# A change to a kernel

A Trainium2 kernel in raw Bass for eight cores. Each change is traced through the code before it is run; then its result is given, and at the end why.

## The inputs

From the reference program:

~~~python
kernel_name = 'mk_seq_postln_d1_jaxref_1024_b1b399'
~~~

The reference program's inputs, by name, type and shape, before any split over the cores:

~~~text
L0_attn_x: float32 [4, 4096, 1024]
L0_attn_ln1_g: float32 [1024]
L0_attn_ln1_b: float32 [1024]
L0_attn_wq: float32 [1024, 1024]
L0_attn_wk: float32 [1024, 1024]
L0_attn_wv: float32 [1024, 1024]
L0_attn_wo: float32 [1024, 1024]
L0_attn_bo: float32 [1024]
L0_attn_ln2_g: float32 [1024]
L0_attn_ln2_b: float32 [1024]
L0_attn_w_ff1: float32 [1024, 4096]
L0_attn_b_ff1: float32 [4096]
L0_attn_w_ff2: float32 [4096, 1024]
L0_attn_b_ff2: float32 [1024]
L0_attn_w_d: float32 [1024, 1024]
L0_attn_b_d: float32 [1024]
L0_ffn_w_gate: int32 [3072, 1024]
L0_ffn_w_up: int32 [3072, 1024]
L0_ffn_w_down: int32 [1024, 3072]
~~~

## The kernel

This version passes the check below. Parts that the changes do not touch are left out, as marked.

~~~python
import numpy as np
import ml_dtypes
from contextlib import ExitStack
import concourse.bass as bass
import concourse.mybir as mybir
from concourse.bass_utils import run_bass_kernel_spmd
F32 = mybir.dt.float32
BF16 = mybir.dt.bfloat16
I32 = mybir.dt.int32
AF = mybir.ActivationFunctionType
ALU = mybir.AluOpType
AX = mybir.AxisListType
BF = ml_dtypes.bfloat16
D = 1024
# ... lines 15 to 18 left out
KB = 1024
# ... lines 20 to 32 left out
    def at(self, event):
        return self, self.value[event]
# ... lines 35 to 38 left out
    def wait_ge(self, sig, value):
        if self.passed.get(sig.name, 0) < value:
            self.passed[sig.name] = value
            self.e.wait_ge(sig.sem, value)
def build_nc():
# ... lines 44 to 47 left out
    wq_d = nc.dram_tensor("wq", [128, 8192], F32, kind="ExternalInput")
    wv_d = nc.dram_tensor("wv", [128, 8192], F32, kind="ExternalInput")
    wo_d = nc.dram_tensor("wo", [128, 8192], F32, kind="ExternalInput")
    f1_d = nc.dram_tensor("wff1", [4 * 128, 8192], F32, kind="ExternalInput")
    f2_d = nc.dram_tensor("wff2", [4 * 128, 8192], F32, kind="ExternalInput")
    wd_d = nc.dram_tensor("wdd", [128, 8192], F32, kind="ExternalInput")
    wg_d = nc.dram_tensor("wgT", [3 * 128, 8192], BF16, kind="ExternalInput")
    wu_d = nc.dram_tensor("wuT", [3 * 128, 8192], BF16, kind="ExternalInput")
    wn_d = nc.dram_tensor("wdT", [3 * 128, 8192], BF16, kind="ExternalInput")
    bias_d = nc.dram_tensor("bias", [3 * 128, D], F32, kind="ExternalInput")
# ... lines 58 to 61 left out
    def at(name, cols, dtype, off):
        return nc.alloc_sbuf_tensor_at(name, [128, cols], dtype, offset=base + off)
    oR, oT, oS3, oS4, oS0, oS1, oS2, oG, oXA, oBI, oM = [
# ... lines 65 to 74 left out
    S = {k: at("S%d" % k, 8192, BF16, o)
         for k, o in ((0, oS0), (1, oS1), (2, oS2), (3, oS3), (4, oS4))}
    HT = [at("HT%d" % k, 4096, BF16, oG + 8 * KB * k) for k in range(2)]
    CT = at("CT", 2048, BF16, oXA)
    xh2 = at("xh2", 8192, BF16, oS0)
    GB = [at("GB%d" % k, 4096, BF16, oG + 8 * KB * k) for k in range(2)]
    qn = at("qn", 2048, BF16, oXA)
    Sbc = at("Sbc", 1024, F32, oXA + 4 * KB)
# ... lines 83 to 91 stand in the diff
    qc = at("qc", 1024, F32, oS2 + 12 * KB)
    ED = at("ED", 1024, F32, oS0)
    CC = at("CC", 1024, F32, oS0 + 4 * KB)
    WX = at("WX", 6144, BF16, oXA)
    WG = [at("WG%d" % k, 4096, BF16, o) for k, o in enumerate((oS4, oS1))]
    WU = [at("WU%d" % k, 4096, BF16, o + 8 * KB) for k, o in enumerate((oS4, oS1))]
    WN = [at("WN%d" % k, 4096, BF16, o) for k, o in enumerate((oS0 + 8 * KB, oS3))]
# ... lines 99 to 107 left out
    P = [PS[:, k * 1024:(k + 1) * 1024] for k in range(4)]
    def bank(b, k=1):
        return PS[:, b * 512:(b + k) * 512]
    ident = pv[:, 66:130].bitcast(BF16)
    b1col = lambda c: b1b[:, c:c + 1]
    pcol = lambda o, c: pv[:, o + c:o + c + 1]
    G1, G2, B2, BF1, B1, CEPS = 0, 8, 16, 24, 56, 64
    lcol = lambda L, k: ln[:, 24 * (L % 8) + k:24 * (L % 8) + k + 1]
    MU, VAR, NM, RS, SH, TMP = 12, 13, 14, 15, 16, 17
# ... lines 117 to 133 left out
    wk4 = S[0][:, :].rearrange("p (q c n) -> p q c n", q=4, c=8)
    gs = lambda c, hf: T[:, c * 2048 + hf * 1024:c * 2048 + hf * 1024 + 512]
# ... lines 136 to 142 stand in the diff
    UNITS = [(k, k // 4, k % 4) for k in range(8)]
    PRODS = [(k, q, m) for k in range(8) for q in range(2) for m in range(2)]
    bM1, bM3, bM4, bM5, bM2, bM7, bM6 = 2, 3, 4, 5, 6, 6, 7
    def tok(p, j, l):
        o = p * 1024 + l * 512
        return T[:, :].rearrange("p (c n) -> p c n", c=8)[:, 4 * j:4 * j + 4, o:o + 512]
# ... lines 149 to 154 left out
        return (WG, WU)[m][k % 2][:, :].rearrange("p (c n) -> p c n", c=8)[
            :, 4 * j:4 * j + 4, o:o + 128]
# ... lines 157 to 162 stand in the diff
        i, l = hc // 2, t // 4
        return gview(k)[:, i, hc % 2, l ^ i, (t % 4) * 128:(t % 4) * 128 + 128]
    two = lambda a: a.rearrange("p (x n) -> p x n", x=2)
# ... lines 166 to 198 left out
    cwpair = {0: (0, 1), 1: (2, 0), 2: (1, 2), 3: (0, 1)}
    prot = [1, 3, 2, 0]
# ... lines 201 to 225 stand in the diff
        return Signal(nc, es, "d_" + name, events, 16)
    d_pv, d_ones, d_bo, d_bf2, d_bd = [dsig(k) for k in ("pv", "ones", "bo", "bf2", "bd")]
    d_xa = [dsig("xa%d" % k, (k, k + 8)) for k in range(8)]
# ... lines 229 to 237 stand in the diff
    d_xu = {k: dsig("xu%d" % k, (8 + k,)) for k in (2, 3)}
    d_xt = [dsig("xt%d" % k, range(12 + k, 32, 4)) for k in range(4)]
    d_qt = [dsig("qt%d" % k, range(16 + k, 28, 2)) for k in range(2)] + \
        [dsig("qt%d" % k, (26 + k,)) for k in range(2, 6)]
    d_row = [dsig("row%d" % i, ("xc", "h2", "x3")) for i in range(16)]
# ... lines 243 to 262 left out
    v_ct = sig("v_ct", range(8))
    v_cw = sig("v_cw", (1, 3, 5, 7))
# ... lines 265 to 271 stand in the diff
    p_s_order = v_r.events
# ... lines 273 to 281 stand in the diff
    LTALL = [72 + t for t in range(6)]
    a_ln, a_rs = sig("a_ln", list(range(48)) + list(range(64, 72)) + LTALL + [78]), \
# ... lines 284 to 291 left out
    a_sh = sig("a_sh", list(range(32, 48)) + list(range(64, 72)) + LTALL)
# ... lines 293 to 304 stand in the diff
    a_t = sig("a_t", ["nm", "sq", "lv", "rs", "sh", "y"])
# ... lines 306 to 313 stand in the diff
    p_kq, p_k = sig("p_kq", KQ), sig("p_k", range(4, 32))
# ... lines 315 to 318 left out
    p_bw = sig("p_bw", (0,))
# ... lines 320 to 331 stand in the diff
        if u == 0:
# ... lines 333 to 340 left out
    def tensor_program(e):
        pe = Engine(e)
        free = {}
        def take(*banks):
            for b in banks:
                if b in free:
                    pe.wait_ge(*free[b])
        trb = [0]
        def transpose_tile(j):
            for hb in range(2):
# ... lines 351 to 356 left out
                for k in range(4):
                    c = 4 * hb + k
                    mm = e.transpose(pb[:, k * 128:(k + 1) * 128],
# ... lines 360 to 435 left out
        def ctx(h):
# ... lines 437 to 440 left out
            for ec in range(2):
                for c in range(8):
                    pe.wait_ge(*v_gs.at((c, hf)))
                    w = c * 1024 + h * 256 + ec * 128
                    mm = e.matmul(bank(b)[:, ec * 256:ec * 256 + 256], S[0][:, w:w + 128],
# ... lines 446 to 448 left out
        def cw(h):
            for dc in range(2):
# ... lines 451 to 454 left out
                for ec in range(2):
                    k = 2 * h + ec
                    for hf in range(2):
                        mm = e.matmul(
# ... lines 459 to 464 left out
        def attn(i):
# ... lines 466 to 468 left out
            for m in range(8):
                pe.wait_ge(*cw_ready(m))
                for hf in range(2):
                    mm = e.matmul(
                        P[pr][:, hf * 512:(hf + 1) * 512],
                        QT[:, m * 2048 + i * 128:m * 2048 + i * 128 + 128],
                        S[1][:, m * 1024 + hf * 512:m * 1024 + hf * 512 + 512],
                        start=(m == 0), stop=(m == 7))
# ... lines 477 to 490 stand in the diff
            free[b] = a_ge.at((n, hc))
        def second(n, tile, ws, wt):
            pr = spair[n, tile]
            take(2 * pr, 2 * pr + 1)
            pe.wait_ge(*w_in(wt))
            for hc in range(8):
                pe.wait_ge(*(a_ge.at((n, hc)) if n < 16 else v_g.at((n - 16, hc))))
                for hf in range(2):
                    mm = e.matmul(
                        P[pr][:, hf * 512:(hf + 1) * 512],
                        GB[n % 2][:, hc * 512 + tile * 128:hc * 512 + tile * 128 + 128],
                        S[ws][:, hc * 1024 + hf * 512:hc * 1024 + hf * 512 + 512],
                        start=(hc == 0), stop=(hc == 7))
            mm.then_inc(*p_s((n, tile)))
            free[2 * pr] = free[2 * pr + 1] = v_r.at((n, tile))
        def wd_tile(i):
            pr = wpair[i]
            take(2 * pr, 2 * pr + 1)
            pe.wait_ge(*w_in("wd"))
            pe.wait_ge(*d_x2[i % 3].at(i))
            for c in range(8):
                for hf in range(2):
                    mm = e.matmul(
                        P[pr][:, hf * 512:(hf + 1) * 512], x2T_of(i)[:, c * 128:c * 128 + 128],
                        S[4][:, c * 1024 + hf * 512:c * 1024 + hf * 512 + 512],
                        start=(c == 0), stop=(c == 7))
            mm.then_inc(*p_w(i))
            free[2 * pr] = free[2 * pr + 1] = v_u.at(i)
        fk = [0]
        def gated(n, hc, sw, wt, done, freed):
            t = n % 4
            b = frot[fk[0] % 4]
            fk[0] += 1
            take(b)
            pe.wait_ge(*w_in(wt))
            for j in range(4 * t, 4 * t + 4):
                pe.wait_ge(*d_row[j].at("x3"))
            for c in range(8):
                mm = e.matmul(
                    bank(b), S[sw][:, c * 1024 + hc * 128:c * 1024 + hc * 128 + 128],
                    T[:, c * 2048 + t * 512:c * 2048 + t * 512 + 512],
                    start=(c == 0), stop=(c == 7))
            mm.then_inc(*done((n, hc)))
            free[b] = freed.at((n, hc))
        def prod(b, lhs, rhs, start=True, stop=True):
            for c in range(4):
                mm = e.matmul(bank(b), lhs[:, c, :], rhs[:, c, :],
                              start=start and c == 0, stop=stop and c == 3)
            return mm
# ... lines 540 to 552 stand in the diff
                free[0] = free[1] = v_r.at((n, tile))
        def down(f):
            if f[0] == "b":
                half_second(*f[1:])
# ... lines 557 to 561 left out
            for hc in range(4):
                for hf in range(2):
                    mm = e.matmul(bank(hf), gtile(k, hc, t),
                                  WN[k % 2][:, hc * 1024 + hf * 512:hc * 1024 + hf * 512 + 512],
# ... lines 566 to 571 stand in the diff
            behind3, behind6 = fillers(k, q, m)
            pe.wait_ge(*g_w.at(u))
            take(bM5)
            prod(bM5, wsum(m, q, 3), tok(p, 1, 1))
            take(bM2)
            prod(bM2, wsum(m, q, 2), tok(p, 0, 0)).then_inc(*p_m(u + ("Q",)))
            take(bM4)
            pe.wait_ge(*v_t.at((p, 21)))
# ... lines 580 to 650 left out
        for i in range(28, 32):
            q_tile(i)
            if i == 29:
# ... lines 654 to 656 left out
                for hf in range(2):
                    mm = e.matmul(P[2][:, hf * 512:(hf + 1) * 512], ones[:, :],
# ... lines 659 to 675 left out
        for i in range(16):
# ... lines 677 to 699 stand in the diff
                gated(n + 1, hc, 1, "wu0", p_up, v_g)
            for tile in range(4):
                second(16 + n, tile, 3, "wn0")
        for u in PRODS:
# ... lines 704 to 707 left out
    def vector_program(e):
        ve = Engine(e)
# ... lines 710 to 727 left out
        def newton(L):
            mu, v, h, y, z, sh = [lcol(L, k) for k in (MU, VAR, NM, RS, TMP, SH)]
            hi, yi = h.bitcast(I32), y.bitcast(I32)
            ve.wait_ge(*v_ag.at(L))
            e.tensor_scalar(h, v, EPS, 0.5, ALU.add, ALU.mult).then_inc(*v_nt((L, 0)))
            ve.wait_ge(*v_nt.at((L, 0)))
            e.tensor_scalar(yi, hi, 1, None, ALU.logical_shift_right).then_inc(*v_nt((L, 1)))
            ve.wait_ge(*v_nt.at((L, 1)))
            e.tensor_scalar(yi, yi, -1.0, RSQ, ALU.mult, ALU.add).then_inc(*v_nt((L, 2)))
            for k in range(3):
                ve.wait_ge(*v_nt.at((L, 2 + 2 * k)))
                e.tensor_scalar(z, y, h, y, ALU.mult, ALU.mult).then_inc(*v_nt((L, 3 + 2 * k)))
                ve.wait_ge(*v_nt.at((L, 3 + 2 * k)))
                e.tensor_scalar(y, z, -1.5, y, ALU.add, ALU.mult).then_inc(*v_nt((L, 4 + 2 * k)))
            ve.wait_ge(*v_nt.at((L, 8)))
            e.tensor_scalar(sh, mu, y, -1.0, ALU.mult, ALU.mult).then_inc(*v_nt((L, 9)))
# ... lines 744 to 847 left out
        def down(f):
# ... lines 849 to 855 left out
            if k in (0, 4):
                ve.wait_ge(*v_r.at((16 + i // 4, i % 4)))
            else:
                ve.wait_ge(*v_r.at(("u", k - 1, t)))
            if k == 7 and (t == 6 or t in ASTAT):
                if t < 6:
                    ve.wait_ge(*a_y.at(t))
                e.scalar_tensor_tensor(
                    rrow(i), bank(b, 2), S127 * S127, rrow(i), ALU.mult, ALU.add,
                    accum_out=l4[:, 24:25] if t == 6 else lcol(72 + t, 0)).then_inc(*v_r(f))
# ... lines 866 to 871 stand in the diff
            ve.wait_ge(*p_m.at(u + ("1",)))
            ve.wait_ge(*a_q.at(u))
            if m:
                ve.wait_ge(*a_m.at((k, q, 1)))
            elif (k, q) != (0, 0):
# ... lines 877 to 885 left out
            e.tensor_tensor(CC[:, :], bank(bM3, 2), qc[:, :], ALU.add).then_inc(*v_m(u + ("C",)))
            down(behind3)
            ve.wait_ge(*v_m.at(u + ("D",)))
            e.tensor_tensor(ED[:, :], ED[:, :], bank(bM1, 2), ALU.add).then_inc(*v_m(u + ("S",)))
            ve.wait_ge(*p_m.at(u + ("6",)))
            ve.wait_ge(*v_m.at(u + ("S",)))
            e.tensor_tensor(ED[:, :], ED[:, :], bank(bM7, 2), ALU.add).then_inc(*v_m(u + ("F",)))
            if u == (7, 1, 1):
                gv = gview(7)[:, :, 1, 0, :]
# ... lines 895 to 897 left out
        def token_sum(p, x):
            B = lambda j, l: tok(p, j, l)
# ... lines 900 to 905 left out
            e.tensor_tensor(out, in0, in1, op).then_inc(*v_t((p, x)))
        def second(n, tile):
            i = 4 * (n % 4) + tile
            src = P[spair[n, tile]][:, :]
# ... lines 910 to 919 stand in the diff
            ve.wait_ge(*g_xd.at(i))
            ve.wait_ge(*a_x2.at(i))
# ... lines 922 to 929 stand in the diff
            src = dst if n == 0 else slh(8 * n + hc)
# ... lines 931 to 937 stand in the diff
            r15 = rrow(15)
            for k in range(4):
                r = r15[:, k * 256:(k + 1) * 256]
                ve.wait_ge(*p_lt.at(k))
                ve.wait_ge(*v_r.at(("u", 6, 7)))
                e.scalar_tensor_tensor(r, bank(LASTB[k])[:, 0:256], S127 * S127, r,
                                       ALU.mult, ALU.add).then_inc(*v_lt(k))
# ... lines 945 to 1017 left out
        for j in range(4, 8):
            ve.wait_ge(*d_row[j].at("h2"))
# ... lines 1020 to 1039 stand in the diff
                if n == 1 and hc == 3:
                    ve.wait_ge(*p_up.at((1, 7)))
                    ve.wait_ge(*p_w.at(15))
                    ve.wait_ge(*d_row[14].at("x3"))
                    ve.wait_ge(*d_row[15].at("x3"))
# ... lines 1045 to 1071 left out
    def scalar_program(e):
        ac = Engine(e)
# ... lines 1074 to 1121 left out
        def q_exp(i):
# ... lines 1123 to 1129 left out
            for h in range(4):
                op = e.activation(
                    qrow(i)[:, h * 256:(h + 1) * 256],
                    P[qpair(i)][:, h * 256:(h + 1) * 256], AF.Exp,
                    bias=qs[:, o + 4 + h:o + 5 + h], scale=0.25,
# ... lines 1135 to 1143 left out
        def attn_ln(i):
# ... lines 1145 to 1151 left out
            e.activation(xh2[:, (i % 8) * 1024:(i % 8 + 1) * 1024], rrow(i), AF.Identity,
                         bias=lcol(L, SH), scale=lcol(L, RS)).then_inc(*a_xh(i))
        def scale_h2(k, c):
# ... lines 1155 to 1157 left out
            e.activation(r, r, AF.Identity, bias=pcol(B2, c),
                         scale=pcol(G2, c)).then_inc(*a_h2((k, c)))
        def gelu(n, hc):
            ac.wait_ge(*p_f1.at((n, hc)))
            if n >= 2:
                ac.wait_ge(*p_s.at((n - 2, 3)))
            else:
                for i in range(28, 32):
                    ac.wait_ge(*q_turn(i).at(i))
# ... lines 1167 to 1184 stand in the diff
            e.activation(rrow(i), rrow(i), AF.Identity, bias=lcol(L, SH),
                         scale=lcol(L, RS)).then_inc(*a_xr(i))
# ... lines 1187 to 1193 stand in the diff
                if 8 * n + hc >= 10:
                    k = 8 * n + hc - 2
                    ac.wait_ge(*v_g.at((k // 8, k % 8)))
            e.activation(dst, bank(b), AF.Silu, scale=S127).then_inc(*a_si((n, hc)))
        def quad(k, q, m):
            u = (k, q, m)
            ac.wait_ge(*p_m.at(u + ("Q",)))
            if u != (0, 0, 0):
                before = PRODS[PRODS.index(u) - 1]
# ... lines 1203 to 1208 left out
            gv = gview(k)[:, :, q]
# ... lines 1210 to 1306 left out
        for c in range(4):
# ... lines 1308 to 1333 stand in the diff
        for k, q, m in PRODS:
# ... lines 1335 to 1355 left out
    def gpsimd_program(e):
        gp = Engine(e)
# ... lines 1358 to 1369 left out
        def add_bo(i):
            gp.wait_ge(*d_row[i].at("xc"))
            gp.wait_ge(*d_bo.at(0))
            e.tensor_tensor(rrow(i), rrow(i), BI[:, :], ALU.add).then_inc(*g_bo(i))
        def add_bff2(i):
            gp.wait_ge(*d_bf2.at(0))
            gp.wait_ge(*a_xh.at(i))
            e.tensor_tensor(rrow(i), rrow(i), BI[:, :], ALU.add).then_inc(*g_b2(i))
        def add_bd(i):
            gp.wait_ge(*d_xd[i % 2].at(i))
            gp.wait_ge(*d_bd.at(0))
# ... lines 1381 to 1386 stand in the diff
            gp.wait_ge(*v_m.at((k, q, 1, "CF"[x])))
            e.tensor_tensor(gv, gv, two((CC, ED)[x][:, :]), ALU.mult).then_inc(*g_m((k, q, x)))
        def weight_sums(k, q, m):
            u = (k, q, m)
            A = lambda i, j: wblk(k, m, q, i, j)
            gp.wait_ge(*(d_ug, d_uu)[m][k % 2].at(k))
            if k:
                gp.wait_ge(*p_m.at((k - 1, q, m, "1")))
# ... lines 1395 to 1416 left out
        gp.wait_ge(*p_cw.at(7))
        gp.wait_ge(*d_row[15].at("xc"))
# ... lines 1419 to 1421 left out
        gp.wait_ge(*p_o.at(15))
        gp.wait_ge(*d_row[14].at("h2"))
        load(1, f2_d, 0, "f2_0")
# ... lines 1425 to 1454 stand in the diff
        for k in range(8):
# ... lines 1456 to 1468 left out
    def sync_program(e):
        sp = Engine(e)
# ... lines 1471 to 1478 left out
        def turn_q(i):
            i0 = i - 16
            dst = QT[:, :].rearrange("p (m n) -> p m n", m=8)[:, :, i0 * 128:(i0 + 1) * 128]
            sp.wait_ge(*v_qn.at(i))
            sp.wait_ge(*v_xn.at(15))
            e.dma_start_transpose(dst, qrow(i)).then_inc(*q_turn(i)(i))
        def load_xc(i):
            e.dma_start(rrow(i), x_d[(16 + i) * 128:(17 + i) * 128, :]).then_inc(*d_row[i]("xc"))
        def load_xd(i):
# ... lines 1488 to 1506 stand in the diff
            for src, dst, done in ((wg_d, WG, d_ug), (wu_d, WU, d_uu)):
                rows = src[r * 128:(r + 1) * 128, :].rearrange("p (c n) -> p c n", c=8)
                e.dma_start(dst[k % 2][:, :].rearrange("p (c n) -> p c n", c=8),
                            rows[:, :, h:h + 512]).then_inc(*done[k % 2](k))
        def load_down(k):
            r, h = 1 + (k % 4) // 2, 4096 * (k % 2)
            e.dma_start(WN[k % 2][:, :],
                        wn_d[r * 128:(r + 1) * 128, h:h + 4096]).then_inc(*d_un[k % 2](k))
# ... lines 1515 to 1557 left out
        for i in range(16):
            sp.wait_ge(*a_xh.at(i))
            sp.wait_ge(*p_cx.at(3))
            e.dma_start_transpose(Tcol(i), xh2[:, (i % 8) * 1024:(i % 8 + 1) * 1024]
                                  ).then_inc(*d_row[i]("h2"))
            if i == 12:
                sp.wait_ge(*g_bo.at(15))
# ... lines 1565 to 1579 stand in the diff
        load_gate_up(1)
        load_down(0)
        for k in range(7):
            sp.wait_ge(*p_s.at(("u", k - 1, 7) if k else (19, 3)))
            load_down(k + 1)
            if k < 6:
                sp.wait_ge(*p_m.at((k, 1, 1, "6")))
# ... lines 1587 to 1631 left out
    bias = np.concatenate([np.broadcast_to(f(k), (128, D)) for k in ("bo", "b_ff2", "b_d")], 0)
# ... lines 1633 to 1637 left out
        bias=np.ascontiguousarray(bias), pvec=pvec,
    )
    in_maps = []
    for core in range(8):
# ... lines 1642 to 1653 left out
    for core in range(8):
# ... lines 1655 to 1657 left out
~~~

## The check

Each version is built for the chip and then run in the instruction-level simulator with its race detector on. The run must end, and the outputs must be finite and agree with the reference within bounds. A version can fail by a data race, a semaphore race, a deadlock, NaN or inf, wrong values, a read of memory that it has not written, or a refusal by the build. The simulator fills memory that was never written with NaN and refuses most reads of bytes that still belong to an earlier tile. The race detector takes semaphore waits and drains, with what follows from them, as order. Queue order serves between TensorE's matmuls and transposes, except in the row-tile case below; on another engine it does not order a compute instruction's write after an earlier compute instruction's read, whatever the distance. It also counts as data races, when nothing orders them, two engines on one PSUM bank and 32-partition quadrant, reads included; two matmuls from different row tiles of one tiling mode into one bank and quadrant; and two Pool instructions in which different Q7 cores both read or both write the same 16 partitions, the cores being counted from each operand's start partition. A wait on an engine's compute instruction covers its earlier compute instructions. Most reads of SBUF or PSUM bytes last written under another tensor's name are refused, padding included.

## Change 1, to the kernel above

~~~diff
--- before.py
+++ after.py
@@ -83,9 +83,16 @@
     xsD = at("xsD", 2048, F32, oXA)
     acc = at("acc", 1024, F32, oBI)
     BI = at("BI", 1024, F32, oBI)
-    x2b = at("x2b", 3072, BF16, oS2)
-    x2T = at("x2T", 3072, BF16, oS2 + 6 * KB)
-    x3b = at("x3b", 2048, BF16, oS2 + 12 * KB)
+    x2b = at("x2b", 3072, BF16, oS2 + 8 * KB)
+    x2T = [at("x2T%d" % k, 1024, BF16, oS2 + o * KB) for k, o in enumerate((14, 0, 2))]
+    x3b = at("x3b", 2048, BF16, oS2 + 4 * KB)
+    F1 = [at("F1_%d" % k, 4096, BF16, oS0 + 8 * KB * k) for k in range(2)]
+    F2 = [at("F2_%d" % k, 4096, BF16, oS3 + 8 * KB * k) for k in range(2)]
+    FT = [at("FT%d" % k, 6144, BF16, o) for k, o in enumerate((oS4, oS1))]
+    FX = at("FX", 3072, BF16, oXA)
+    fq = [at("fq%d" % k, 1024, F32, o + 12 * KB) for k, o in enumerate((oS4, oS1))]
+    fE = at("fE", 1024, F32, oS2)
+    fC = at("fC", 1024, F32, oS2 + 4 * KB)
     junk = at("junk", 1024, BF16, oS2)
     TX = at("TX", 6144, BF16, oS2)
     TY = at("TY", 4096, BF16, oS3 + 8 * KB)
@@ -136,7 +143,7 @@
     rrow = lambda i: R[:, i * 1024:(i + 1) * 1024]
     xd = lambda i: xsD[:, (i % 2) * 1024:(i % 2 + 1) * 1024]
     x2b_of = lambda i: x2b[:, (i % 3) * 1024:(i % 3 + 1) * 1024]
-    x2T_of = lambda i: x2T[:, (i % 3) * 1024:(i % 3 + 1) * 1024]
+    x2T_of = lambda i: x2T[i % 3][:, :]
     x3b_of = lambda i: x3b[:, (i % 2) * 1024:(i % 2 + 1) * 1024]
     slh = lambda k: sl[:, (k % 2) * 512:(k % 2) * 512 + 512]
     Tcol = lambda i: T[:, :].rearrange("p (c n) -> p c n", c=8)[:, :, i * 128:(i + 1) * 128]
@@ -157,6 +164,26 @@
     def wsum(m, q, x):
         o = ((q * 2 + m) * 3 + x - 1) * 512
         return WX[:, o:o + 512].rearrange("p (c n) -> p c n", c=4)
+    FUNITS = range(12)
+    FSETS = [("f", k, q) for k in FUNITS for q in range(2)]
+    def ftsum(p, x):
+        return FT[p][:, (x - 1) * 2048:x * 2048].rearrange("p (c n) -> p c n", c=4)
+    def fblk(k, q, i, j):
+        o = i * 256 + q * 128
+        return F1[k % 2][:, :].rearrange("p (c n) -> p c n", c=8)[:, 4 * j:4 * j + 4, o:o + 128]
+    def fwsum(q, x):
+        o = (q * 3 + x - 1) * 512
+        return FX[:, o:o + 512].rearrange("p (c n) -> p c n", c=4)
+    def ffillers(k, q):
+        if k == 0:
+            return [("b", 3, 2 * q + n // 2, n % 2) for n in range(4)]
+        return [("f", k - 1, 4 * q + n) for n in range(4)]
+    def fadds(f, n):
+        if f[0] == "b":
+            return [f[1:3]] if f[3] == 1 else []
+        return [f + (0,), f + (1,)] if n == 1 else [f]
+    def fdone(k, t):
+        return ("f", k, t, 1) if k < 11 and t % 4 == 1 else ("f", k, t)
     def gview(k):
         return GB[k % 2][:, :].rearrange("p (i q l n) -> p i q l n", i=2, q=2, l=2)
     def gtile(k, hc, t):
@@ -201,25 +228,22 @@
     opair = lambda i: prot[(i + 1) % 4]
     spair, wpair = {}, {}
     pk = 16
-    for n in range(12):
+    for n in range(3):
         for t in range(4):
             pk += 1
             spair[n, t] = pk % 2
-    for s in range(18):
-        if s < 16:
-            pk += 1
-            spair[12 + s // 4, s % 4] = pk % 2
-        if s >= 2:
-            pk += 1
-            wpair[s - 2] = pk % 2
+    for t in range(4):
+        spair[3, t] = 0
+    fpair = [(2 * t) % 3 for t in range(8)]
+    for t in range(16):
+        wpair[t] = (2 * t + 1) % 3 if t < 8 else t % 2
+    pk = 15
     for n in range(4):
         for t in range(4):
             pk += 1
             spair[16 + n, t] = pk % 2 if n < 3 else 0
     arot, frot = [6, 7, 4, 5, 0, 1], [4, 5, 6, 7]
     fbank = lambda n, hc: arot[hc % 6] if n == 0 else frot[hc % 4]
-    s_f1 = [2, 3, 0, 1]
-    s_f2 = [1, 4, 2, 3]
     def sig(name, events):
         return Signal(nc, es, name, events)
     def dsig(name, events=(0,)):
@@ -229,9 +253,10 @@
     d_xb = [dsig("xb%d" % k, range(16 + k, 32, 2)) for k in range(2)]
     d_wk = [dsig("wk%d" % k) for k in range(4)]
     d_S = [dsig("S%d" % k, ev) for k, ev in enumerate((
-        ("wv", "f1_2", "wg0"), ("wq", "f2_0", "f1_3", "wu0"), ("wo", "f1_0", "f2_2"),
-        ("f1_1", "f2_3", "wn0"), ("f2_1", "wd")))]
+        ("wv", "wg0"), ("wq", "f2_0", "wu0"), ("wo", "f1_0"), ("wn0",), ("wd",)))]
     w_in = lambda name: [d for d in d_S if name in d.value][0].at(name)
+    d_f1 = [dsig("f1u%d" % b, range(b, 12, 2)) for b in range(2)]
+    d_f2 = [dsig("f2u%d" % b, range(b, 12, 2)) for b in range(2)]
     d_ug = [dsig("ug%d" % b, range(b, 8, 2)) for b in range(2)]
     d_uu = [dsig("uu%d" % b, range(b, 8, 2)) for b in range(2)]
     d_un = [dsig("un%d" % b, range(b, 8, 2)) for b in range(2)]
@@ -265,7 +290,10 @@
     v_o = sig("v_o", range(16))
     v_nm = sig("v_nm", list(range(32, 48)) + list(range(64, 72)) + LTAIL)
     v_h2 = sig("v_h2", range(4, 8))
-    v_r = sig("v_r", [(n, t) for n in range(19) for t in range(4)] +
+    v_r = sig("v_r", [(n, t) for n in range(3) for t in range(4)] +
+              [x for u in FSETS for n, f in enumerate(ffillers(*u[1:])) for x in fadds(f, n)] +
+              [("f", 11, t) for t in range(8)] +
+              [(n, t) for n in range(16, 19) for t in range(4)] +
               [f[1:3] if f[0] == "b" else f for u in PRODS for f in fillers(*u)
                if f[0] == "u" or f[3] == 1] +
               [("u", 7, t) for t in TAIL])
@@ -273,9 +301,11 @@
     v_u = sig("v_u", range(16))
     v_nt = sig("v_nt", [(L, k) for L in range(48, 64) for k in range(10)])
     v_g = sig("v_g", [(n, hc) for n in range(4) for hc in range(8)])
-    v_m = sig("v_m", [u + (x,) for u in PRODS for x in "DCSF"])
+    v_m = sig("v_m", [u + (x,) for u in FSETS for x in "ECDSF"] +
+              [u + (x,) for u in PRODS for x in "DCSF"])
     v_y = sig("v_y", (0,))
-    v_t = sig("v_t", [(0, x) for x in (1, 2, 3, 12, 21)] + [(1, x) for x in (1, 3, 21, 2, 12)])
+    v_t = sig("v_t", [("f", p, x) for p in range(2) for x in (1, 2, 3, 12, 21)] +
+              [(0, x) for x in (1, 2, 3, 12, 21)] + [(1, x) for x in (1, 3, 21, 2, 12)])
     v_end = sig("v_end", [14, "y0", "y1"])
     v_lt = sig("v_lt", range(4))
     v_lb = sig("v_lb", range(4))
@@ -293,12 +323,13 @@
     a_xh = sig("a_xh", range(16))
     a_h2 = sig("a_h2", [(0, c) for c in range(8)] + [(1, c) for c in range(4)] +
                [(k, c) for k in (2, 3) for c in range(8)])
-    a_ge = sig("a_ge", [(n, hc) for n in range(16) for hc in range(8)])
+    a_ge = sig("a_ge", [(n, hc) for n in range(4) for hc in range(8)] +
+               [u + (x,) for u in FSETS for x in "CF"])
     a_x2 = sig("a_x2", range(16))
     a_x3 = sig("a_x3", range(16))
     a_xr = sig("a_xr", range(16))
     a_si = sig("a_si", [(n, hc) for n in range(4) for hc in range(8)])
-    a_q = sig("a_q", PRODS)
+    a_q = sig("a_q", FSETS + PRODS)
     a_m = sig("a_m", [(k, q, x) for k in range(8) for q in range(2) for x in range(2)])
     a_y = sig("a_y", range(8))
     a_sq = sig("a_sq", [(t, x) for t in ASTAT for x in range(2)])
@@ -306,8 +337,8 @@
     g_ac = sig("g_ac", range(32))
     g_bo, g_b2, g_xd = sig("g_bo", range(16)), sig("g_b2", range(16)), sig("g_xd", range(16))
     g_y = sig("g_y", range(8, 14))
-    g_ws = sig("g_ws", PRODS)
-    g_w = sig("g_w", PRODS)
+    g_ws = sig("g_ws", FSETS + PRODS)
+    g_w = sig("g_w", FSETS + PRODS)
     g_m = sig("g_m", [(k, q, x) for k in range(8) for q in range(2) for x in range(2)
                       if (k, q, x) != (7, 1, 1)])
     p_tt = sig("p_tt", [(j, hb) for j in range(10) for hb in range(2)])
@@ -320,12 +351,13 @@
     p_cx = sig("p_cx", range(4))
     p_cw = sig("p_cw", range(8))
     p_o = sig("p_o", range(16))
-    p_f1 = sig("p_f1", [(n, hc) for n in range(16) for hc in range(8)])
+    p_f1 = sig("p_f1", [(n, hc) for n in range(4) for hc in range(8)])
     p_s = sig("p_s", p_s_order)
     p_w = sig("p_w", range(16))
     p_gt = sig("p_gt", [(n, hc) for n in range(4) for hc in range(8)])
     p_up = sig("p_up", [(n, hc) for n in range(4) for hc in range(8)])
-    p_m = sig("p_m", [u + (x,) for u in PRODS for x in "Q136"])
+    p_m = sig("p_m", [u + (x,) for u in FSETS for x in "Q4316"] +
+              [u + (x,) for u in PRODS for x in "Q136"])
     p_lt = sig("p_lt", range(4))
     exps = lambda j: a_ex.at((j, 3) if j < 4 else j)
     def ht_done(u):
@@ -477,14 +509,14 @@
             mm.then_inc(*p_o(i))
             free[2 * pr] = free[2 * pr + 1] = v_o.at(i)
         def ff1(n, hc):
-            q, t = n // 4, n % 4
+            t = n
             b = fbank(n, hc)
             take(b)
-            pe.wait_ge(*w_in("f1_%d" % q))
+            pe.wait_ge(*w_in("f1_0"))
             for c in range(8):
                 pe.wait_ge(*(v_h2.at(c) if t == 1 and c >= 4 else a_h2.at((t, c))))
                 mm = e.matmul(
-                    bank(b), S[s_f1[q]][:, c * 1024 + hc * 128:c * 1024 + hc * 128 + 128],
+                    bank(b), S[2][:, c * 1024 + hc * 128:c * 1024 + hc * 128 + 128],
                     T[:, c * 2048 + t * 512:c * 2048 + t * 512 + 512],
                     start=(c == 0), stop=(c == 7))
             mm.then_inc(*p_f1((n, hc)))
@@ -540,13 +572,13 @@
         def half_second(n, tile, part):
             if part == 0:
                 take(0, 1)
-            pe.wait_ge(*w_in("wn0"))
+            pe.wait_ge(*w_in("wn0" if n >= 16 else "f2_0"))
             for hc in range(4 * part, 4 * part + 4):
-                pe.wait_ge(*v_g.at((n - 16, hc)))
+                pe.wait_ge(*(v_g.at((n - 16, hc)) if n >= 16 else a_ge.at((n, hc))))
                 for hf in range(2):
                     mm = e.matmul(bank(hf),
                                   GB[n % 2][:, hc * 512 + tile * 128:hc * 512 + tile * 128 + 128],
-                                  S[3][:, hc * 1024 + hf * 512:hc * 1024 + hf * 512 + 512],
+                                  S[3 if n >= 16 else 1][:, hc * 1024 + hf * 512:hc * 1024 + hf * 512 + 512],
                                   start=(hc == 0), stop=(hc == 7))
             if part == 1:
                 mm.then_inc(*p_s((n, tile)))
@@ -566,6 +598,64 @@
                                   start=(hc == 0), stop=(hc == 3))
             mm.then_inc(*p_s(f))
             free[0] = free[1] = v_r.at(f)
+        def ff2_half(k, t, hf, b):
+            for hc in range(4):
+                mm = e.matmul(bank(b), gtile(k, hc, t),
+                              F2[k % 2][:, hc * 1024 + hf * 512:hc * 1024 + hf * 512 + 512],
+                              start=(hc == 0), stop=(hc == 3))
+            return mm
+        def ff_down(f, n):
+            if f[0] == "b":
+                half_second(*f[1:])
+                return
+            k, t = f[1], f[2]
+            pe.wait_ge(*d_f2[k % 2].at(k))
+            pe.wait_ge(*a_ge.at(("f", k, 1, "F")))
+            done = fadds(f, n)
+            for hf in range(2):
+                take(hf)
+                mm = ff2_half(k, t, hf, hf)
+                if len(done) == 2:
+                    mm.then_inc(*p_s(done[hf]))
+            if len(done) == 1:
+                mm.then_inc(*p_s(f))
+            free[0], free[1] = v_r.at(done[0]), v_r.at(done[-1])
+        def ff_set(k, q):
+            p, u = k // 6, ("f", k, q)
+            A = lambda i, j: fblk(k, q, i, j)
+            fill = ffillers(k, q)
+            pe.wait_ge(*g_w.at(u))
+            take(bM5)
+            prod(bM5, fwsum(q, 3), tok(p, 1, 1))
+            take(bM2)
+            prod(bM2, fwsum(q, 2), tok(p, 0, 0)).then_inc(*p_m(u + ("Q",)))
+            ff_down(fill[0], 0)
+            take(bM4)
+            pe.wait_ge(*v_t.at(("f", p, 21)))
+            prod(bM4, A(1, 1), tok(p, 1, 0)).then_inc(*p_m(u + ("4",)))
+            take(bM3)
+            prod(bM3, A(0, 0), tok(p, 0, 1)).then_inc(*p_m(u + ("3",)))
+            ff_down(fill[1], 1)
+            take(bM1)
+            prod(bM1, fwsum(q, 1), ftsum(p, 1)).then_inc(*p_m(u + ("1",)))
+            ff_down(fill[2], 2)
+            take(bM6)
+            pe.wait_ge(*a_q.at(u))
+            prod(bM7, A(0, 1), ftsum(p, 3))
+            prod(bM6, A(1, 0), ftsum(p, 2)).then_inc(*p_m(u + ("6",)))
+            ff_down(fill[3], 3)
+            free[bM5] = a_q.at(u)
+            free[bM4] = v_m.at(u + ("C",))
+            free[bM1] = free[bM3] = v_m.at(u + ("S",))
+            free[bM7] = free[bM6] = v_m.at(u + ("F",))
+        def ff_last(t):
+            b = 2 * fpair[t]
+            take(b, b + 1)
+            pe.wait_ge(*d_f2[1].at(11))
+            pe.wait_ge(*a_ge.at(("f", 11, 1, "F")))
+            ff2_half(11, t, 0, b)
+            ff2_half(11, t, 1, b + 1).then_inc(*p_s(("f", 11, t)))
+            free[b] = free[b + 1] = v_r.at(("f", 11, t))
         def quad(k, q, m):
             p, u = k // 4, (k, q, m)
             A = lambda i, j: wblk(k, m, q, i, j)
@@ -677,23 +767,22 @@
             attn(i)
         for hc in range(8):
             ff1(0, hc)
-        for n in range(12):
+        for n in range(3):
             for hc in range(8):
                 ff1(n + 1, hc)
             for tile in range(4):
-                second(n, tile, s_f2[n // 4], "f2_%d" % (n // 4))
-        for s in range(20):
-            if s < 16:
-                second(12 + s // 4, s % 4, s_f2[3], "f2_3")
+                second(n, tile, 1, "f2_0")
+        for _, k, q in FSETS:
+            ff_set(k, q)
+        for s in range(16):
+            if s < 8:
+                ff_last(s)
+            wd_tile(s)
             for k in range(2):
-                if s < 12:
-                    ff1(13 + s // 4, 2 * (s % 4) + k)
-                elif s < 16:
-                    gated(0, 2 * (s - 12) + k, 0, "wg0", p_gt, a_si)
-                else:
-                    gated(0, 2 * (s - 16) + k, 1, "wu0", p_up, v_g)
-            if 2 <= s < 18:
-                wd_tile(s - 2)
+                if 8 <= s < 12:
+                    gated(0, 2 * (s - 8) + k, 0, "wg0", p_gt, a_si)
+                elif s >= 12:
+                    gated(0, 2 * (s - 12) + k, 1, "wu0", p_up, v_g)
         for n in range(3):
             for hc in range(8):
                 gated(n + 1, hc, 0, "wg0", p_gt, a_si)
@@ -866,6 +955,55 @@
             else:
                 e.scalar_tensor_tensor(rrow(i), bank(b, 2), S127 * S127, rrow(i), ALU.mult,
                                        ALU.add).then_inc(*v_r(f))
+        def ff_add(f):
+            k, t = f[1], f[2]
+            i = 8 * (k // 6) + t
+            b, cols = (2 * fpair[t] if k == 11 else 0), slice(0, 1024)
+            if len(f) == 4:
+                cols = slice(f[3] * 512, f[3] * 512 + 512)
+            ve.wait_ge(*p_s.at(f))
+            ve.wait_ge(*v_r.at((i // 4, i % 4) if k in (0, 6) else fdone(k - 1, t)))
+            e.tensor_tensor(rrow(i)[:, cols], rrow(i)[:, cols], bank(b, 2)[:, cols],
+                            ALU.add).then_inc(*v_r(f))
+        def ff_adds(f, n):
+            for x in fadds(f, n):
+                if f[0] == "b":
+                    second(*x)
+                else:
+                    ff_add(x)
+        def ff_set(k, q):
+            u = ("f", k, q)
+            fill = ffillers(k, q)
+            before = FSETS[FSETS.index(u) - 1] if u != FSETS[0] else None
+            ff_adds(fill[0], 0)
+            ve.wait_ge(*p_m.at(u + ("4",)))
+            ve.wait_ge(*a_q.at(u))
+            if before:
+                ve.wait_ge(*a_ge.at(before + ("F",)))
+            e.tensor_tensor(fE[:, 0:512], bank(bM4), fq[k // 6][:, 0:512],
+                            ALU.subtract).then_inc(*v_m(u + ("E",)))
+            ve.wait_ge(*p_m.at(u + ("3",)))
+            e.tensor_tensor(fC[:, :], bank(bM3, 2), fq[k // 6][:, :], ALU.add).then_inc(*v_m(u + ("C",)))
+            ff_adds(fill[1], 1)
+            ve.wait_ge(*p_m.at(u + ("1",)))
+            e.tensor_tensor(fE[:, 512:1024], bank(bM1), fq[k // 6][:, 512:1024],
+                            ALU.subtract).then_inc(*v_m(u + ("D",)))
+            ve.wait_ge(*v_m.at(u + ("D",)))
+            e.tensor_tensor(fE[:, :], fE[:, :], bank(bM1, 2), ALU.add).then_inc(*v_m(u + ("S",)))
+            ff_adds(fill[2], 2)
+            ve.wait_ge(*p_m.at(u + ("6",)))
+            ve.wait_ge(*v_m.at(u + ("S",)))
+            e.tensor_tensor(fE[:, :], fE[:, :], bank(bM7, 2), ALU.add).then_inc(*v_m(u + ("F",)))
+            ff_adds(fill[3], 3)
+        def ff_token_sum(p, x):
+            B = lambda j, l: tok(p, j, l)
+            out, in0, in1, op = {
+                1: (ftsum(p, 1), B(0, 0), B(1, 1), ALU.add),
+                2: (ftsum(p, 2), B(0, 0), B(0, 1), ALU.add),
+                3: (ftsum(p, 3), B(1, 0), B(1, 1), ALU.add),
+                12: (B(0, 1), B(0, 1), B(1, 1), ALU.subtract),
+                21: (B(1, 0), B(1, 0), B(0, 0), ALU.subtract)}[x]
+            e.tensor_tensor(out, in0, in1, op).then_inc(*v_t(("f", p, x)))
         def quad(k, q, m):
             u = (k, q, m)
             behind3, behind6 = fillers(k, q, m)
@@ -910,10 +1048,8 @@
             ve.wait_ge(*p_s.at((n, tile)))
             if n < 4:
                 ve.wait_ge(*g_b2.at(i))
-            elif 16 <= n < 20:
+            else:
                 ve.wait_ge(*a_xr.at(i))
-            else:
-                ve.wait_ge(*v_r.at((n - 4, tile)))
             e.tensor_tensor(rrow(i), rrow(i), src, ALU.add).then_inc(*v_r((n, tile)))
         def w_out(i):
             ve.wait_ge(*p_w.at(i))
@@ -922,8 +1058,7 @@
             e.tensor_tensor(rrow(i), P[wpair[i]][:, :], xd(i), ALU.add).then_inc(*v_u(i))
             ve.wait_ge(*v_u.at(i))
             ln_stats(48 + i, rrow(i))
-            if i < 14:
-                newton(48 + i)
+            newton(48 + i)
         fk = [8]
         def gate_up(n, hc, b):
             dst = GB[n % 2][:, hc * 512:(hc + 1) * 512]
@@ -931,7 +1066,7 @@
             ve.wait_ge(*a_si.at((n, hc)))
             ve.wait_ge(*p_up.at((n, hc)))
             if n > 0:
-                ve.wait_ge(*p_s.at((16 + n - 2, 3)))
+                ve.wait_ge(*p_s.at((16 + n - 2, 3) if n > 1 else ("f", 11, 7)))
             e.scalar_tensor_tensor(dst, src, S127 * S127, bank(b),
                                    ALU.mult, ALU.mult).then_inc(*v_g((n, hc)))
         def last_tile():
@@ -1020,20 +1155,28 @@
         for c in range(4, 8):
             r = T[:, c * 2048 + 512:c * 2048 + 1024]
             e.tensor_scalar(r, r, pcol(G2, c), pcol(B2, c), ALU.mult, ALU.add).then_inc(*v_h2(c))
-        for n in range(12):
+        for n in range(3):
             for tile in range(4):
                 second(n, tile)
-        for s in range(20):
-            if s < 16:
-                second(12 + s // 4, s % 4)
-            else:
+            if n == 0:
+                ve.wait_ge(*p_f1.at((1, 7)))
+                for x in (1, 2, 3, 12, 21):
+                    ff_token_sum(0, x)
+        for _, k, q in FSETS:
+            ff_set(k, q)
+            n = 2 * (k - 1) + q
+            if 0 <= n < 5:
+                ve.wait_ge(*p_s.at((3, 3)))
+                ve.wait_ge(*p_f1.at((3, 7)))
+                ff_token_sum(1, (1, 2, 3, 12, 21)[n])
+        for s in range(16):
+            if s < 8:
+                ff_add(("f", 11, s))
+            w_out(s)
+            if s >= 12:
                 for k in range(2):
-                    gate_up(0, 2 * (s - 16) + k, frot[fk[0] % 4])
+                    gate_up(0, 2 * (s - 12) + k, frot[fk[0] % 4])
                     fk[0] += 1
-                if s in (17, 18):
-                    newton(48 + s - 3)
-            if 2 <= s < 18:
-                w_out(s - 2)
         for n in range(3):
             for hc in range(8):
                 gate_up(n + 1, hc, frot[(2 * hc + 1) % 4])
@@ -1167,18 +1310,34 @@
                 ac.wait_ge(*p_q.at(31))
             e.activation(GB[n % 2][:, hc * 512:(hc + 1) * 512], bank(fbank(n, hc)), AF.Gelu,
                          bias=pcol(BF1, (n // 4) * 8 + hc)).then_inc(*a_ge((n, hc)))
+        def ff_set(k, q):
+            u, at0 = ("f", k, q), FSETS.index(("f", k, q))
+            ac.wait_ge(*p_m.at(u + ("Q",)))
+            if at0:
+                ac.wait_ge(*v_m.at(FSETS[at0 - 1] + ("D",)))
+            else:
+                ac.wait_ge(*p_s.at((3, 3) if k else (2, 3)))
+            e.activation(fq[k // 6][:, :], bank(bM5, 2), AF.Identity).then_inc(*a_q(u))
+            gv = gview(k)[:, :, q]
+            ac.wait_ge(*p_s.at(fdone(k - 2, 7) if k >= 2 else (2 + k, 3)))
+            for x, src, l in (("C", fC, 1), ("F", fE, 0)):
+                ac.wait_ge(*v_m.at(u + (x,)))
+                for i in range(2):
+                    op = e.activation(gv[:, i, l, :], two(src[:, :])[:, i, :], AF.Gelu,
+                                      bias=pcol(BF1, 4 * (k % 6 + 2) + 2 * i + q))
+                op.then_inc(*a_ge(u + (x,)))
         def x2_copy(i):
-            ac.wait_ge(*v_r.at((12 + i // 4, i % 4)))
+            ac.wait_ge(*v_r.at(fdone(5 if i < 8 else 11, i % 8)))
             if i >= 3:
                 ac.wait_ge(*d_x2[i % 3].at(i - 3))
-            else:
-                ac.wait_ge(*p_s.at((11, 3)))
             e.activation(x2b_of(i), rrow(i), AF.Identity).then_inc(*a_x2(i))
         def x3_act(i):
             L = 48 + i
             ac.wait_ge(*v_nt.at((L, 9)))
             if i >= 2:
                 ac.wait_ge(*d_row[i - 2].at("x3"))
+            else:
+                ac.wait_ge(*a_ge.at(("f", 11, 1, "C")))
             e.activation(x3b_of(i), rrow(i), AF.Identity, bias=lcol(L, SH),
                          scale=lcol(L, RS)).then_inc(*a_x3(i))
             ac.wait_ge(*a_x3.at(i))
@@ -1187,7 +1346,7 @@
         def silu(n, hc, b):
             ac.wait_ge(*p_gt.at((n, hc)))
             if n == 0:
-                ac.wait_ge(*p_s.at((14, 3)))
+                ac.wait_ge(*p_s.at(fdone(10, 7)))
                 dst = GB[0][:, hc * 512:(hc + 1) * 512]
             else:
                 dst = slh(8 * n + hc)
@@ -1308,26 +1467,26 @@
             scale_h2(1, c)
         for hc in range(8):
             gelu(0, hc)
-        for n in range(12):
+        for n in range(3):
             for hc in range(8):
                 gelu(n + 1, hc)
                 if n < 2:
                     scale_h2(n + 2, hc)
+        for _, k, q in FSETS:
+            ff_set(k, q)
+            if k == 10 or (k, q) == (11, 0):
+                x2_copy(2 * (k - 10) + q)
         fk = [0]
-        for s in range(20):
-            if 3 <= s < 17:
-                x3_act(s - 3)
-            if s < 16:
-                x2_copy(s)
-            if s < 12:
+        for s in range(16):
+            if s + 3 < 16:
+                x2_copy(s + 3)
+            if s >= 1:
+                x3_act(s - 1)
+            if 8 <= s < 12:
                 for k in range(2):
-                    gelu(13 + s // 4, 2 * (s % 4) + k)
-            elif s < 16:
-                for k in range(2):
-                    silu(0, 2 * (s - 12) + k, frot[fk[0] % 4])
+                    silu(0, 2 * (s - 8) + k, frot[fk[0] % 4])
                     fk[0] += 1
-            if s in (17, 18):
-                x3_act(s - 3)
+        x3_act(15)
         for n in range(3):
             for hc in range(8):
                 silu(n + 1, hc, frot[(2 * hc) % 4])
@@ -1381,6 +1540,27 @@
             e.tensor_tensor(xd(i), xd(i), BI[:, :], ALU.add).then_inc(*g_xd(i))
         def load(slot, src, row, name):
             e.dma_start(S[slot][:, :], src[row * 128:(row + 1) * 128, :]).then_inc(*d_S[slot](name))
+        def load_ff1(k):
+            r, h = (k % 6 + 2) // 2, 512 * (k % 2)
+            rows = f1_d[r * 128:(r + 1) * 128, :].rearrange("p (c n) -> p c n", c=8)
+            e.dma_start(F1[k % 2][:, :].rearrange("p (c n) -> p c n", c=8),
+                        rows[:, :, h:h + 512]).then_inc(*d_f1[k % 2](k))
+        def load_ff2(k):
+            r, h = (k % 6 + 2) // 2, 4096 * (k % 2)
+            e.dma_start(F2[k % 2][:, :],
+                        f2_d[r * 128:(r + 1) * 128, h:h + 4096]).then_inc(*d_f2[k % 2](k))
+        def ff_weight_sums(k, q):
+            u = ("f", k, q)
+            A = lambda i, j: fblk(k, q, i, j)
+            gp.wait_ge(*d_f1[k % 2].at(k))
+            if k:
+                gp.wait_ge(*p_m.at(("f", k - 1, q, "1")))
+            e.tensor_tensor(fwsum(q, 3), A(0, 0), A(0, 1), ALU.add)
+            e.tensor_tensor(fwsum(q, 2), A(1, 0), A(1, 1), ALU.add)
+            e.tensor_tensor(fwsum(q, 1), A(0, 0), A(1, 1), ALU.add).then_inc(*g_ws(u))
+            gp.wait_ge(*g_ws.at(u))
+            e.tensor_tensor(A(0, 1), A(0, 1), A(1, 1), ALU.subtract)
+            e.tensor_tensor(A(1, 0), A(1, 0), A(0, 0), ALU.subtract).then_inc(*g_w(u))
         def hidden(k, q, x):
             gv = gview(k)[:, :, q, 1 - x, :]
             gp.wait_ge(*a_m.at((k, q, x)))
@@ -1425,30 +1605,32 @@
         for i in range(16):
             add_bff2(i)
         gp.wait_ge(*d_row[15].at("h2"))
-        gp.wait_ge(*w_in("f2_0"))
-        load(3, f1_d, 1, "f1_1")
-        load(4, f2_d, 1, "f2_1")
-        for i in range(8, 16):
-            gp.wait_ge(*d_row[i].at("h2"))
-        load(0, f1_d, 2, "f1_2")
-        gp.wait_ge(*p_f1.at((3, 7)))
-        load(2, f2_d, 2, "f2_2")
-        gp.wait_ge(*p_s.at((3, 3)))
-        load(1, f1_d, 3, "f1_3")
-        gp.wait_ge(*p_f1.at((7, 7)))
-        load(3, f2_d, 3, "f2_3")
-        gp.wait_ge(*p_s.at((7, 3)))
-        load(4, wd_d, 0, "wd")
-        gp.wait_ge(*p_f1.at((11, 7)))
+        for k in range(2):
+            load_ff1(k)
+            load_ff2(k)
+        for q in range(2):
+            ff_weight_sums(0, q)
+        for k in range(12):
+            if k < 11:
+                for q in range(2):
+                    ff_weight_sums(k + 1, q)
+            gp.wait_ge(*p_m.at(("f", k, 1, "6")))
+            if k < 10:
+                load_ff1(k + 2)
+            if 1 <= k < 11:
+                gp.wait_ge(*p_s.at(fdone(k - 1, 7)))
+                load_ff2(k + 1)
+            if k == 5:
+                gp.wait_ge(*v_m.at(("f", 5, 1, "D")))
+                load(4, wd_d, 0, "wd")
         load(0, wg_d, 0, "wg0")
-        for i in range(12):
+        gp.wait_ge(*v_m.at(("f", 11, 1, "D")))
+        load(1, wu_d, 0, "wu0")
+        for i in range(16):
             add_bd(i)
-        gp.wait_ge(*p_f1.at((15, 7)))
-        load(1, wu_d, 0, "wu0")
-        for i in range(12, 16):
-            add_bd(i)
-        gp.wait_ge(*p_s.at((15, 3)))
-        load(3, wn_d, 0, "wn0")
+            if i == 9:
+                gp.wait_ge(*p_s.at(("f", 11, 7)))
+                load(3, wn_d, 0, "wn0")
         gp.wait_ge(*v_u.at(15))
         for u in PRODS[:4]:
             weight_sums(*u)
@@ -1488,19 +1670,19 @@
             if i >= 2:
                 sp.wait_ge(*v_u.at(i - 2))
             else:
-                sp.wait_ge(*p_cw.at(7))
+                sp.wait_ge(*p_m.at(("f", 11, 1, "1")))
             e.dma_start(xd(i), x_d[(16 + i) * 128:(17 + i) * 128, :]).then_inc(*d_xd[i % 2](i))
         def turn_x2(i):
             sp.wait_ge(*a_x2.at(i))
             if i >= 3:
                 sp.wait_ge(*p_w.at(i - 3))
-            else:
-                sp.wait_ge(*p_s.at((11, 3)))
+            elif i:
+                sp.wait_ge(*a_ge.at(("f", 11, 1, "F")))
             e.dma_start_transpose(x2T_of(i).rearrange("p (c n) -> p c n", c=8),
                                   x2b_of(i)).then_inc(*d_x2[i % 3](i))
         def turn_x3(i):
             sp.wait_ge(*a_x3.at(i))
-            sp.wait_ge(*p_f1.at((12 + i // 4, 7)))
+            sp.wait_ge(*p_m.at(("f", 5 if i < 8 else 11, 1, "6")))
             e.dma_start_transpose(Tcol(i), x3b_of(i)).then_inc(*d_row[i]("x3"))
         def load_gate_up(k):
             r, h = 1 + (k % 4) // 2, 512 * (k % 2)
@@ -1565,15 +1747,17 @@
                 e.dma_start(BI[:, :], bias_d[128:256, :]).then_inc(*d_bf2(0))
         sp.wait_ge(*g_b2.at(15))
         e.dma_start(BI[:, :], bias_d[256:384, :]).then_inc(*d_bd(0))
+        turn_x2(0)
         load_xd(0)
         load_xd(1)
-        for s in range(20):
-            if 1 <= s < 17:
-                turn_x2(s - 1)
-            if s >= 4:
-                turn_x3(s - 4)
-            if 2 <= s < 16:
-                load_xd(s)
+        turn_x2(1)
+        turn_x2(2)
+        for s in range(16):
+            if s + 3 < 16:
+                turn_x2(s + 3)
+            if s + 2 < 16:
+                load_xd(s + 2)
+            turn_x3(s)
         sp.wait_ge(*p_w.at(15))
         load_gate_up(0)
         sp.wait_ge(*p_up.at((3, 7)))
~~~

### Trace

1. Hunks in order.
   - x2b, x2T and x3b move inside oS2. New F1 (oS0), F2 (oS3), FT and fq (oS4, oS1), FX (oXA), fE and fC (oS2).
   - x2T_of becomes list indexing. New helpers fblk, ftsum, fwsum, ffillers, fadds, fdone.
   - spair and wpair are rewritten and fpair is new. d_S loses events; d_f1 and d_f2 appear. The v_r, v_m, v_t, a_ge, a_q, g_ws, g_w, p_m and p_f1 event lists change.
   - TensorE: ff1 keeps n = 0..3, half_second also serves f2_0, ff_set and ff_last are added, and the order is changed.
   - Vector: ff_add, ff_set and ff_token_sum are added. Scalar: ff_set is added, x2_copy and x3_act are moved.
   - Pool: unit loads and weight sums replace the whole-matrix loads. Sync: waits of load_xd, turn_x2 and turn_x3 change.

2. Is the seven-product arithmetic right? Pool forms w3=A00+A01, w2=A10+A11, w1=A00+A11, then A01-=A11 and A10-=A00. Banks 5 and 6 hold M5 and M2, and fq is [M5, M2]. fC = banks 3,4 + fq = [M3+M5, M4+M2], the two off-diagonal blocks. fE = [M4-M5, M1-M2], then + banks 2,3 ([M1, M3]), then + banks 6,7 ([M7, M6]), the two diagonal blocks. Scalar puts C at l=1 and F at l=0, and `gtile` reads `l ^ i`, which maps (0,1) and (1,0) to 1. Bias column `4 * (k % 6 + 2) + 2 * i + q` matches weight offset `i * 256 + q * 128`. Values agree.

3. Are the banks freed properly? bM2 and bM7 are both bank 6; `pe.wait_ge(*a_q.at(u))` stands before the bM7 product. Bank 7 is taken through `take(bM6)`. Banks 2 and 3 wait for "S", 4 for "C", 5 for a_q, 6 and 7 for "F". ff_last(0) uses banks 0,1, wd_tile(0) banks 2,3, ff_last(1) banks 4,5, each through take. Closed by the free entries written at the end of ff_set.

4. Do the fillers cycle? Set (0,0) runs ("b",3,0,0), ("b",3,0,1), ("b",3,1,0), ("b",3,1,1). In set (6,0), fillers are unit 5 tiles 0..3; tile 1 splits into two p_s events, one per bank, and two v_r events. The v_r list is built by the same fadds in the same order. ff_down waits for a_ge(k-1,1,"F"), whose inputs lie in an earlier set. The last trip, unit 11, goes to ff_last for tiles 0..7, with `("f", 11, t)` in v_r. No cycle appears.

5. Placement in oS2, in KiB: fE 0-4, fC 4-8, x2b 8-14, x2T0 14-16, x2T1 0-2, x2T2 2-4, x3b 4-8. turn_x2(1) waits for a_ge(11,1,"F"), the last read of fE; x3_act(0) waits for a_ge(11,1,"C"), the last read of fC. x2_copy(0) runs during unit 10, on bytes 8-10, which f1_0 held last; the gelu of (3,7) on the same engine waited for p_f1. Those overlaps close.

6. FT[0] and FT[1]. FT[1] overlays S[1], and its first sum follows `ve.wait_ge(*p_s.at((3, 3)))`. wd goes to S[4] after p_m(5,1,"6") and v_m(5,1,"D"), the last readers of FT[0] and fq[0]. Closed.

7. First loads into F1. xh2 lies at oS0, row i in slot i % 8, 2 KiB each. F1[0] covers slots 0-3, read by the transposes of rows 8-11; F1[1] covers slots 4-7, rows 12-15. The removed block was `for i in range(8, 16): gp.wait_ge(*d_row[i].at("h2"))`, ahead of the old load into slot 0. What remains is row 14 (kept, before f2_0) and `gp.wait_ge(*d_row[15].at("h2"))`. Could add_bff2 cover the others? It waits for a_xh, the write of xh2 by Scalar, which precedes the transpose read. scale_h2 of chunks 2 and 3, which needs rows 8-15, comes later in gelu's loop, and Pool does not wait for it. Each row has its own d_row semaphore, and the Trainium skill's DMA page says completion is not FIFO per issuing engine. So no printed line orders the reads of xh2 rows 8-13 before `load_ff1(0)` and `load_ff1(1)` write those bytes. Lines of attn_ln are left out, but they precede the transposes of the last rows. This is an open write-after-read.

8. Token sums in place. At n == 0 Vector runs, after p_f1(1,7), `for x in (1, 2, 3, 12, 21): ff_token_sum(0, x)`. Sum 2 reads B(0,1); sum 3 reads B(1,0) and B(1,1). Then 12 writes B(0,1) and 21 writes B(1,0). Is there a wait between? The body of ff_token_sum is one `e.tensor_tensor(...).then_inc(*v_t(("f", p, x)))` with no wait_ge, and the loop has none. v_t("f",0,2) and ("f",0,3) are never waited for by Vector here. Queue order on Vector does not order a write after an earlier read under the check, whatever the distance. So 12 against 2, and 21 against 3, are unordered on every schedule. The old call sites are left out, so whether they held waits is not shown.

9. For p = 1 the same five sums fall one to a set, n = 0..4, with ff_set between them. Does something there cover sum 2 before 12? ff_set waits on v_m(u+"D") and v_m(u+"S") of Vector itself, later instructions than sum 2, and a wait covers earlier ones. That half closes, which marks the p = 0 burst as the exception.

10. Pool's weight sums: A(0,1) and A(1,0) are rewritten only after `gp.wait_ge(*g_ws.at(u))`. FX reuse waits for p_m(k-1,q,"1"), and Q precedes "1" on TensorE. That wait, present on Pool, is the kind missing in step 8.

11. Forecast. Two unordered write-after-read pairs stand: F1 loads over xh2 while transposes of rows 8-13 may still read, met first in time, and the in-place token sums on Vector. Both are ordering faults with likely correct values otherwise, so the race detector should be what stops this version.

Verdict before the run: it fails with a data race (chance of passing: 13 in 100).

### Result

The version passed the check. It also gave the right result on a Trainium2 chip.

## Why change 1 passed

A near version failed with a data race:

~~~text
RaceCondition: Single-core race (core 0)
READ(S1_53) without proper synchronization with prior op WRITE(fq_80) which is Activation instruction #367, but this READ is only synchronized with Activation instructions through #365.
Prior Instruction I-11051 : ACT Activation out=[dt.float32@fq_80_set:[[1024, 128], [1, 1024]]] in=[dt.float32@PS_set+2560:[[4096, 128], [1, 1024]], 0, 1, 0] func=ActivationFunctionType.Identity  update:S[a_q]++1
[cut]
~~~

From that version to this one:

~~~diff
--- before.py
+++ after.py
@@ -91,5 +91,5 @@
     FT = [at("FT%d" % k, 6144, BF16, o) for k, o in enumerate((oS4, oS1))]
     FX = at("FX", 3072, BF16, oXA)
-    fq = at("fq", 1024, F32, oS1 + 12 * KB)
+    fq = [at("fq%d" % k, 1024, F32, o + 12 * KB) for k, o in enumerate((oS4, oS1))]
     fE = at("fE", 1024, F32, oS2)
     fC = at("fC", 1024, F32, oS2 + 4 * KB)
@@ -981,11 +981,11 @@
             if before:
                 ve.wait_ge(*a_ge.at(before + ("F",)))
-            e.tensor_tensor(fE[:, 0:512], bank(bM4), fq[:, 0:512],
+            e.tensor_tensor(fE[:, 0:512], bank(bM4), fq[k // 6][:, 0:512],
                             ALU.subtract).then_inc(*v_m(u + ("E",)))
             ve.wait_ge(*p_m.at(u + ("3",)))
-            e.tensor_tensor(fC[:, :], bank(bM3, 2), fq[:, :], ALU.add).then_inc(*v_m(u + ("C",)))
+            e.tensor_tensor(fC[:, :], bank(bM3, 2), fq[k // 6][:, :], ALU.add).then_inc(*v_m(u + ("C",)))
             ff_adds(fill[1], 1)
             ve.wait_ge(*p_m.at(u + ("1",)))
-            e.tensor_tensor(fE[:, 512:1024], bank(bM1), fq[:, 512:1024],
+            e.tensor_tensor(fE[:, 512:1024], bank(bM1), fq[k // 6][:, 512:1024],
                             ALU.subtract).then_inc(*v_m(u + ("D",)))
             ve.wait_ge(*v_m.at(u + ("D",)))
@@ -1318,5 +1318,5 @@
             else:
                 ac.wait_ge(*p_s.at((3, 3) if k else (2, 3)))
-            e.activation(fq[:, :], bank(bM5, 2), AF.Identity).then_inc(*a_q(u))
+            e.activation(fq[k // 6][:, :], bank(bM5, 2), AF.Identity).then_inc(*a_q(u))
             gv = gview(k)[:, :, q]
             ac.wait_ge(*p_s.at(fdone(k - 2, 7) if k >= 2 else (2 + k, 3)))
@@ -1622,4 +1622,5 @@
                 load_ff2(k + 1)
             if k == 5:
+                gp.wait_ge(*v_m.at(("f", 5, 1, "D")))
                 load(4, wd_d, 0, "wd")
         load(0, wg_d, 0, "wg0")
~~~

The riskiest place is the second tenant of the byte range of S[1]. `ffillers` puts the fillers ("b", 3, tile, part) into both sets of unit 0, so `half_second` still reads f2_0 from S[1]. At the first set Scalar has waited only for that set's "Q" products, which precede the fillers on TensorE, and for `p_s.at((3, 3) if k else (2, 3))`, that is (2,3).

The near version kept `fq` at `oS1 + 12 * KB`, which holds f2_0's last 4 KiB (hc 6 and 7, read by part 1). Its message names the Activation write of fq from PS offset 2560 (bank 5, `bM5`) against a read of S1_53. The reader's own line is cut, but once (2,3) is done the only matmuls that still read f2_0's last 4 KiB are the part 1 fillers. The weights would really be overwritten, so this is more than a bookkeeping race.

Here `fq[k // 6]` uses oS4 for units 0 to 5. `fq[1]`, at oS1, is first written at unit 6, by when Scalar has waited for `p_s.at(fdone(k - 2, 7) ...)` in earlier sets; those events follow (3,3).

FT fills KiB 0 to 12 and fq KiB 12 to 16, so they do not overlap. The move creates a new need, met by `gp.wait_ge(*v_m.at(("f", 5, 1, "D")))` before wd is loaded into S[4]: "D" is the last read of fq[0].

The trace in hindsight. Step 7 went wrong. It cited the page's warning that completion is not FIFO, but that example is a k = 1 DMA after a k = 16 one. These transposes have one shape and one issuer (`sync`), so likely the same k and engines. The DMA page says each engine's semaphore write lands after every earlier write of that engine; row 15's full count then covers rows 8 to 13, and a landed row has been read.

Step 8 called the token sums a race "on every schedule". Its facts stand: `ff_token_sum` prints no wait, so sums 2 and 12, and 3 and 21, have none between them. The stated check rule would make these write-after-read pairs races, yet the run passed. No printed line or message explains that; the rule and the result disagree. The VectorE page's stale-data measurements concern read-after-write, so they did not establish harm here.

Step 6 checked FT[1] against f2_0 but not fq[1], which lies on the bytes where the near version failed; here its first write, at unit 6, is late enough.

To carry over. When scratch is laid over a weight buffer, compare its first write with the last deferred reader of those weights, here the fillers carried into unit 0. Before calling two DMAs of one issuer unordered, compare their shapes and engine counts.
